# A change to a kernel

A Trainium2 kernel in raw Bass. Each change is traced through the code before it is run; then its result is given, and at the end why.

## The inputs

From the reference program:

~~~python
kernel_name = 'mk_metaformer_d2_conv_nchw128_r4_c515b0'
~~~

The reference program's inputs, by name, type and shape:

~~~text
x: float32 [4, 32, 28, 28]
L0_conv_w_shift1: float32 [32, 32, 1, 1]
L0_conv_w_add1: float32 [32, 32, 1, 1]
L0_conv_bn1_gamma: float32 [32]
L0_conv_bn1_beta: float32 [32]
L0_conv_bn1_mean: float32 [32]
L0_conv_bn1_var: float32 [32]
L0_conv_w_shift2: float32 [32, 32, 3, 3]
L0_conv_w_add2: float32 [32, 32, 3, 3]
L0_conv_bn2_gamma: float32 [32]
L0_conv_bn2_beta: float32 [32]
L0_conv_bn2_mean: float32 [32]
L0_conv_bn2_var: float32 [32]
L0_ffn_ffn_w1: float32 [33, 19, 32, 128]
L0_ffn_ffn_b1: float32 [33, 19, 128]
L0_ffn_ffn_w2: float32 [33, 19, 128, 32]
L0_ffn_ffn_b2: float32 [33, 19, 32]
L0_ffn_wq: float32 [33, 19, 32, 32]
L0_ffn_wk: float32 [33, 19, 32, 32]
L0_ffn_wv: float32 [33, 19, 32, 32]
L0_ffn_wo: float32 [33, 19, 32, 32]
L0_ffn_attn_mask: bool [33, 19]
L0_ffn_ffn_mask: bool [33, 19]
L1_conv_w1: float32 [32, 32, 3, 3]
L1_conv_b1: float32 [32]
L1_conv_w2: float32 [32, 32, 3, 3]
L1_conv_b2: float32 [32]
L1_conv_s_in: float32 [1]
L1_conv_s_a1: float32 [1]
L1_conv_s_a2: float32 [1]
L1_ffn_sigma: float32 [16]
L1_ffn_phi: float32 [1024, 16]
L1_ffn_M_u: float32 [4, 3, 32, 32]
L1_ffn_M_phi_plus: float32 [4, 16, 32, 32]
L1_ffn_M_phi_minus: float32 [4, 16, 32, 32]
L1_ffn_log_weights: float32 [4]
L1_ffn_gumbel: float32 [4]
~~~

## The kernel

This version passes the check below. Parts that the changes do not touch are left out, as marked.

~~~python
from contextlib import ExitStack, contextmanager
import concourse.bass as bass
from concourse import mybir
F32 = mybir.dt.float32
BF16 = mybir.dt.bfloat16
I32 = mybir.dt.int32
U32 = mybir.dt.uint32
U8 = mybir.dt.uint8
ALU = mybir.AluOpType
ACT = mybir.ActivationFunctionType
AX = mybir.AxisListType
ds = bass.ds
P = 128
NIMG, C, SIDE = 4, 32, 28
T = SIDE * SIDE
QU = T // 4
HT = T // 2
HROWS = SIDE // 2
PS_ = SIDE + 2
PADF = 904
NB, NOPS, HID = 33, 19, 128
STEPS = (3, 4, 3)
WARM = dict(inputs=6, means=4, squares=2, deviations=4, choice=8, weights=8, exponentials=2, sums=2, copies=11, evictions=3, relus=4, values=3)
SHORT = 7
OPW = 1024
QT, NQ = 112, 7
NK = 16
NPH = T // 2
QC, Q0 = (4 * QT, 3 * QT), (0, 4 * QT)
PR = 4
ADDS = (5, 4)
ADDED = (0, 5, 9)
LE, LO = NPH + 127, NPH + 128
MAGIC = 12582912.0
SCALE = float(C) ** -0.5
SEGS = [(0, 49, 3), (49, 98, 2), (98, 196, 1), (196, 392, 0)]
PC = dict(g=0, be=2, mu=4, va=6, cb=8, sc=10, lw=13, gu=17, sg=21, n=25)
_c, CC = 0, {}
for _n, _w in (("bones", 128), ("vsel", 32), ("spread", 512), ("eps5", 1), ("eps6", 1), ("head", 0), ("ident", 128), ("nident", 128), ("sel1", 256), ("sel2", 256), ("corr", 128),
               ("perm", 128), ("zero", 128), ("ones", 128), ("dsel", 128), ("dmask", 1),
               ("iota", 4), ("blk4", NB), ("opw", NOPS)):
    CC[_n] = _c
    _c += _w
CC["n"] = _c
def on_scalar(c8, cg=0):
    return c8 in (1, 4, 6)
RG = 5
CQ = 8
NG = CQ + 9 * CQ
ON_ACT = [on_scalar(g % CQ) for g in range(NG)]
ACT_UPTO = [sum(ON_ACT[:g]) for g in range(NG + 1)]
DVE_UPTO = [g - a for g, a in enumerate(ACT_UPTO)]
@contextmanager
def active_steps(e, code):
    assert STEPS[0] * STEPS[1] * STEPS[2] >= NB
    with e.Fori(0, STEPS[0]):
        with e.If(e.snap(code, min_val=0, max_val=4 * NB + 7) > 0):
            with e.Fori(0, STEPS[1]):
                with e.If(e.snap(code, min_val=0, max_val=4 * NB + 7) > 0):
                    with e.Fori(0, STEPS[2]):
                        c = e.snap(code, min_val=0, max_val=4 * NB + 7)
# ... lines 62 to 66 left out
def build(nc, x, par, con, ws1, wa1c, wa1r, ws2, wa2c, wa2r, amt, fmt, fwa, fwb, aw,
          cw1, cw2, phe, pho, mpp, mpm, mu, out):
    with ExitStack() as ctx:
        def sb(name, shape, dt=F32):
            return ctx.enter_context(nc.sbuf_tensor(name, shape, dt))
        def sem(name):
            return ctx.enter_context(nc.semaphore(name))
        PS = ctx.enter_context(nc.psum_tensor("PS", [P, 8, 512], F32))
        X = sb("X", [P, T]); XN = sb("XN", [P, T])
        TMP = sb("TMP", [P, NIMG * PS_ * PS_])
        XC, SQ, SD, RS = (TMP[:, n * T:n * T + T] for n in range(4))
        SDC = sb("SDC", [P, QU]); RSC = sb("RSC", [P, QU]); Y1 = sb("Y1", [P, T])
        H1P = sb("H1P", [P, PADF]); S2P = sb("S2P", [P, PADF])
        Y2R = TMP[:, :].rearrange("p (b t) -> p b t", b=NIMG)
        X1 = sb("X1", [P, T]); HSUM = sb("H", [P, PS_ * SIDE]); H = HSUM[:, 0:T]
        pool_ = sb("pool_", [P, 2 * NQ * T + NK * (NPH + 1)])
        RING = pool_[:, 0:RG * NIMG * T].rearrange("p (n b t) -> p n b t", n=RG, b=NIMG)
        arena = pool_[:, 0:2 * NQ * T]
        HO = pool_[:, 2 * NQ * T:].rearrange("p (k t) -> p k t", k=NK)
        HIDT = arena[:, 0:4 * T].rearrange("p (n t) -> p n t", n=8)
        UEV = arena[:, 0:4 * T].rearrange("p (n t) -> p n t", n=8)
        HE = sb("HE", [P, NK, NPH])
        QZ = sb("QZ", [P, 4, T])
        Y1R = QZ
        PAR = sb("PAR", [P, PC["n"]]); CON = sb("CON", [P, CC["n"]])
        WS1 = sb("WS1", [P, P]); DMK = sb("DMK", [P, 1]); CORRN = sb("CORRN", [P, C])
        WA1 = sb("WA1", [P, CQ]); WA1R = sb("WA1R", [P, C])
        WS2 = sb("WS2", [P, 9, P]); WA2 = sb("WA2", [P, 9 * CQ]); WA2R = sb("WA2R", [P, 9 * C])
        BN = sb("BN", [P, 24])
        AMT = sb("AMT", [P, NOPS * NB], U8); FMT = sb("FMT", [P, NOPS * NB], U8)
        AMF = HSUM[:, 0:NOPS * NB]; KEYT = sb("KEYT", [P, NOPS * NB])
        LOOK = sb("LOOK", [P, NOPS * NB]); NEXT = sb("NEXT", [P, NOPS]); CAND = sb("CAND", [P, NOPS]); MX8 = sb("MX8", [P, 8])
        KMAX = sb("KMAX", [P, 1]); PREV = sb("PREV", [P, 1])
        KINT = sb("KINT", [P, 1], I32); PINT = sb("PINT", [P, 1], I32)
        W1R = sb("W1R", [P, HID + 1]); W2S = sb("W2S", [P, C + 1])
        B2C = sb("B2C", [P, 1])
        B1S = W2S[:, C:C + 1]; B2S = W1R[:, HID:HID + 1]
        W4R = sb("W4R", [P, 4, C])
        VT = sb("VT", [P, NIMG, NQ * C])
        TOPS = sb("TOPS", [P, NQ, NIMG]); REST = sb("REST", [P, NQ, NIMG])
        MB = sb("MB", [P, NQ, P], BF16); MROW = sb("MROW", [P, T], BF16)
        IDB = sb("IDB", [P, QT], BF16); MINUS = sb("MINUS", [P, QT], BF16)
        CEN = sb("CEN", [P, P])
        XS9 = Y1
        UT = WS2[:, 0:8, :]
        KEYS = Y1; QT_ = QZ[:, 0, :]
        NUM = RS; DEN = SD
        PT = arena[:, 0:PR * NIMG * QC[0]].rearrange("p (n b t) -> p n b t", n=PR, b=NIMG)
        RISE = arena[:, 0:2 * NIMG * HT].rearrange("p (n b t) -> p n b t", n=2, b=NIMG)
        APART = arena[:, 8 * HT:9 * HT]
        ACC = arena[:, PR * NIMG * QC[0]:(PR + 1) * NIMG * QC[0]].rearrange("p (b t) -> p b t", b=NIMG)
        CW1 = sb("CW1", [P, 9 * P]); CW2 = sb("CW2", [P, 9 * P])
        CQ1 = sb("CQ1", [P, 9 * P], BF16); CQ2 = sb("CQ2", [P, 9 * P], BF16)
        XQP = H1P[:, 0:PADF // 2].bitcast(BF16); HQP = H1P[:, PADF // 2:PADF].bitcast(BF16)
        WS1N = CQ2[:, 0:2 * C].bitcast(F32)
        WS2N = CQ1[:, 0:9 * 2 * C].bitcast(F32).rearrange("p (k m) -> p k m", k=9)
        NMG = sb("NMG", [P, 1])
        WMX = sb("WMX", [P, 2]); WRW = sb("WRW", [P, 2]); QS = sb("QS", [P, 24])
        MPP = sb("MPP", [P, 4, P]); MPM = sb("MPM", [P, 4, P]); MSC = sb("MSC", [P, 4, P])
        ASEG = sb("ASEG", [P, 2, 4, P]); MUR = sb("MUR", [P, 4, 96]); MUS = sb("MUS", [P, 4, 96])
        MUL = sb("MUL", [P, 4, C]); ULAG = QZ
        WSM = sb("WSM", [P, 48]); WIX = sb("WIX", [P, 8], U32)
        UPZ = CW1[:, 0:2 + 1024]
        URV = CW2[:, 0:1024]
        def con_(name, w=None, rows=P):
            a = CC[name]
            return CON[0:rows, a:a + (w or P)]
        def par_(name, i=0, w=1):
            return PAR[:, PC[name] + i:PC[name] + i + w]
        def half(ap, h):
            return ap[:, h * HT:(h + 1) * HT]
        def quarter(ap, q):
            return ap[:, q * QU:(q + 1) * QU]
        def rows(ap, h, dh=0, dw=0):
            v = ap[:, 0:PS_ * PS_].rearrange("p (a b) -> p a b", a=PS_)
            return v[:, h * HROWS + dh:h * HROWS + dh + HROWS, dw:dw + SIDE]
        def bank(b, w=HT, rows_=slice(0, P)):
            return PS[rows_, b, 0:w]
        def window(tap):
            v = Y2R.rearrange("p b (r c) -> p b r c", r=PS_)
            return v[:, :, tap // 3:tap // 3 + SIDE, tap % 3:tap % 3 + SIDE]
        def inner(b0, h, n=2):
            v = Y2R.rearrange("p b (r c) -> p b r c", r=PS_)
            return v[:, b0:b0 + n, 1 + h * HROWS:1 + h * HROWS + HROWS, 1:1 + SIDE]
        def grid(ap):
            return ap.rearrange("p (a b) -> p a b", b=SIDE)
        SEL = {True: con_("sel1", 256).rearrange("p (c m) -> p c m", c=CQ),
               False: con_("sel2", 256).rearrange("p (c m) -> p c m", c=CQ)}
        def by_image(src, n, c0=0, w=None):
            return [(slice(32 * b, 32 * b + 32), bass.AP(src.tensor, c0 + 8 * n * b, [[32 * n, 4], [n, 8], [1, w or n]])) for b in range(NIMG)]
        s = {n: sem(n) for n in (
            "sp_woke idle_src corr_in ws_rep x_low_in x_in par_in con_in wa1_in w_a_in sum_in mask_in ws2_in cw_in strip_in mst_in "
            "cen_ready ln_mean ln_cent ln_sq ln_var ln_sd ln_rs ln_bc ln_out con_mean con_head "
            "bn_sd bn_ready bn_chain pads zeroed c1_done y1_ready y1_dve ring_free dve_unit act_unit adder_done "
            "h1_ready c2_done y2_ready s2_done s2_ready xs9_ready xs9_chain h2_ready x1_tmp x1_ready "
            "key_chain key_ready row_done decided "
            "ffn_wa ffn_wb att_w ffn_h1 hid_act hid_dve ffn_out ffn_h bias_kept att_proj keys_done q_done v_proj v_done "
            "sc_rise sc_done rise_out top_go st_done top_step top_split top_rows row_act row_dve exp_done acc_done den_done pv_done num_out den_out att_scaled att_wo att_h "
            "wmx_part wmx_rows wmx_row wmx_bc q_sc q_chain cq_chain cq_done x2_ready q_xin cc_done cv_relu cv_q x3_ready x3_sum "
            "wexp w_fill w_soft u_mixed w_chain sg_ready d_chain d_ready lags_in ut_done ut_ready urv_ready u_done uev_act uev_dve mix_done y_ready stored"
        ).split()}
        ctx.enter_context(nc.allow_non_contiguous_dma("weights' rows are short"))
        block = ctx.enter_context(nc.Block())
        @block.sync
        def _(sp):
            sp.dma_start(half(X, 0), half(x, 0)).then_inc(s["x_in"], 16)
            for q, rows_ in by_image(par, PC["n"], 0, PC["cb"]):
                sp.dma_start(PAR[q, 0:PC["cb"]], rows_).then_inc(s["par_in"], 16)
            sp.dma_start(PAR[:, PC["cb"]:], par[:, PC["cb"]:]).then_inc(s["par_in"], 16)
            sp.dma_start(WS1N, bass.AP(ws1.tensor, 0, [[C * P + C, NIMG], [P, C], [1, C]])).then_inc(s["wa1_in"], 16)
            sp.dma_start(WA1[:, :], bass.AP(wa1c.tensor, 0, [[CQ, 4], [C, C], [1, CQ]])).then_inc(s["wa1_in"], 16)
            for b in range(NIMG):
                for g in range(4):
                    sp.dma_start(WS2N[32 * b + 8 * g:32 * b + 8 * g + 8, :, :],
                                 bass.AP(ws2.tensor, (32 * g + 8 * b) * 9 * P + C * b, [[9 * P, 8], [P, 9], [1, C]])).then_inc(s["ws2_in"], 16)
            for q, rows_ in by_image(con, CC["n"], CC["dmask"], 1):
                sp.dma_start(DMK[q, :], rows_).then_inc(s["sum_in"], 16)
            for q, rows_ in by_image(wa1r, C):
                sp.dma_start(WA1R[q, :], rows_).then_inc(s["sum_in"], 16)
            for q, rows_ in by_image(wa2r, 9 * C):
                sp.dma_start(WA2R[q, :], rows_).then_inc(s["sum_in"], 16)
            for q in range(4):
                sp.dma_start(WA2[32 * q:32 * q + 32, :], bass.AP(wa2c.tensor, CQ * q, [[9 * C, C], [C, 9], [1, CQ]])).then_inc(s["w_a_in"], 16)
            sp.dma_start(AMT[0:1, :], amt).then_inc(s["mask_in"], 16)
            sp.dma_start(FMT[0:1, :], fmt).then_inc(s["mask_in"], 16)
            sp.dma_start(HE[:, :, :], bass.AP(phe.tensor, 0, [[1, P], [LE, NK], [1, NPH]])).then_inc(s["strip_in"], 16)
            sp.wait_ge(s["adder_done"], 2)
            sp.dma_start(HO[:, :, :], bass.AP(pho.tensor, 0, [[1, P], [LO, NK], [1, NPH + 1]])).then_inc(s["strip_in"], 16)
            code = sp.alloc_register("sp_code"); which = sp.alloc_register("sp_which")
            raw = sp.alloc_register("sp_raw")
            chosen = sp.alloc_register("sp_chosen")
            def fetch():
                sp.load(raw, KINT[0:1, 0:1], bass_reorder=False)
                sp.reg_mov(code, sp.snap(raw) & (OPW - 1))
                c = sp.snap(code, min_val=0, max_val=4 * NB + 7)
                op = NOPS - (sp.snap(raw, min_val=0, max_val=(NOPS + 1) * OPW - 1) >> OPW.bit_length() - 1)
                sp.reg_mov(which, (NB - (c >> 2)) * NOPS + op)
                w = sp.snap(which, min_val=0, max_val=NB * NOPS - 1)
                with sp.If((c & 1) > 0):
                    sp.dma_start(W4R[:, :, :].rearrange("p i m -> p (i m)"),
                                 aw[ds(w, 1), :, :].broadcast_to([NIMG, C, 4 * C])).then_inc(s["att_w"], 16)
                    sp.nop()
                with sp.If((c & 2) > 0):
                    sp.dma_start(W1R[:, :],
                                 fwa[ds(w, 1), :, :].broadcast_to([NIMG, C, HID + 1])).then_inc(s["ffn_wa"], 16)
                    sp.dma_start(W2S[:, :], fwb[ds(w, 1), :, :].rearrange("a h d -> (a h) d")).then_inc(s["ffn_wb"], 16)
                    sp.nop()
            sp.wait_ge(s["decided"], 1)
            fetch()
            sp.reg_mov(chosen, 1)
            with active_steps(sp, code):
                n = sp.snap(chosen, min_val=1, max_val=NB)
                sp.wait_ge(s["decided"], n + 1)
                sp.sem_inc(s["sp_woke"], 1)
                sp.reg_add(chosen, chosen, 1)
                fetch()
            sp.wait_ge(s["ln_out"], 8)
            for b in range(NIMG):
                for lag in range(3):
                    sp.dma_start(ULAG[32 * lag:32 * lag + 32, b, :], UPZ[32 * b:32 * b + 32, 2 - lag:2 - lag + T]).then_inc(s["lags_in"], 16)
            sp.wait_ge(s["y_ready"], 2)
            sp.dma_start(out, Y1[:, :]).then_inc(s["stored"], 16)
            sp.wait_ge(s["stored"], 16)
        @block.gpsimd
        def _(g):
            hd = CC["head"]
            g.dma_start(CON[:, 0:QU], con[:, 0:QU]).then_inc(s["con_mean"], 16)
            g.dma_start(CON[:, QU:hd], con[:, QU:hd]).then_inc(s["con_head"], 16)
            g.dma_start(CON[:, hd:], con[:, hd:]).then_inc(s["con_in"], 16)
            g.memset(H1P[:, :], 0.0).then_inc(s["pads"], 1)
            g.memset(S2P[:, :], 0.0).then_inc(s["pads"], 1)
            g.wait_ge(s["wa1_in"], 32)
            g.tensor_copy(WS1[:, :].rearrange("p (n m) -> p n m", n=4),
                          WS1N.unsqueeze(1).to_broadcast([P, 4, C])).then_inc(s["ws_rep"], 1)
            g.wait_ge(s["con_in"], 16)
            g.tensor_copy(CORRN[0:C, :].rearrange("p (a c) -> p a c", a=4),
                          con_("corr").rearrange("p (a b c) -> p a b c", a=4, b=NIMG)[0:C, :, 0, :]).then_inc(s["corr_in"], 1)
            g.dma_start(MPP[:, :, :], mpp).then_inc(s["mst_in"], 16)
            g.dma_start(MPM[:, :, :], mpm).then_inc(s["mst_in"], 16)
            for b in range(NIMG):
                g.dma_start(MUR[32 * b:32 * b + 32, :, :], mu).then_inc(s["mst_in"], 16)
            g.dma_start(CW1[:, :], cw1).then_inc(s["cw_in"], 16)
            g.dma_start(CW2[:, :], cw2).then_inc(s["cw_in"], 16)
            g.wait_ge(s["ws2_in"], 256)
# ... lines 251 to 255 left out
            g.memset(MINUS[:, :], -1.0).then_inc(s["zeroed"], 1)
            g.tensor_copy(IDB[:, :], con_("ident", QT)).then_inc(s["zeroed"], 1)
            g.tensor_tensor(CEN[:, :], con_("ident"), con_("bones"), ALU.subtract).then_inc(s["cen_ready"], 1)
            g.wait_ge(s["ln_out"], 2)
            edge = Y2R.rearrange("p b (r c) -> p b r c", r=PS_)
# ... lines 261 to 265 left out
            g.memset(UPZ, 0.0).then_inc(s["zeroed"], 1)
            g.memset(URV, 0.0).then_inc(s["zeroed"], 1)
        @block.scalar
        def _(a):
            def norm(k, eps):
                for h in range(2):
                    if k == 0:
                        a.wait_ge(s["ln_cent"], h + 1)
                    else:
                        a.wait_ge(s["ln_mean"], 2 * k + h + 1)
                    a.activation(half(SQ, h), half(XC, h) if k == 0 else bank(h), ACT.Square).then_inc(s["ln_sq"], 1)
                a.wait_ge(s["ln_var"], k + 1)
                a.activation(SDC[:, :], bank(2, QU), ACT.Sqrt, bias=con_(eps, 1)).then_inc(s["ln_sd"], 1)
            a.dma_start(half(X, 1), half(x, 1)).then_inc(s["x_low_in"], 16)
            a.wait_ge(s["con_head"], 16)
            a.activation(WSM[:, 44:45], con_("eps6", 1), ACT.Sqrt)
            norm(0, "eps6")
            a.wait_ge(s["par_in"], 80)
            a.activation(BN[:, 0:2], par_("va", 0, 2), ACT.Sqrt, bias=con_("eps5", 1)).then_inc(s["bn_sd"], 1)
            a.activation(WSM[:, 36:40], par_("sg", 0, 4), ACT.Sqrt).then_inc(s["sg_ready"], 1)
            a.wait_ge(s["sg_ready"], 1)
            a.activation(WSM[:, 40:44], WSM[:, 36:40], ACT.Sqrt).then_inc(s["sg_ready"], 1)
            a.wait_ge(s["w_chain"], 2)
            a.activation(WSM[:, 8:12], WSM[:, 4:8], ACT.Exp, accum_out=WSM[:, 12:13]).then_inc(s["wexp"], 1)
            a.activation(WSM[:, 44:45], con_("eps6", 1), ACT.Sqrt)
            for h in range(2):
                a.wait_ge(s["c1_done"], h + 1)
# ... lines 293 to 315 left out
            for n in range(9 * CQ):
                g = CQ + n
                if n == CQ:
                    for h in range(2):
                        a.wait_ge(s["s2_done"], h + 1)
                        a.activation(rows(S2P, h, 1, 1), grid(bank(4 + h)), ACT.Copy).then_inc(s["s2_ready"], 1)
                if n == 52:
                    a.wait_ge(s["u_mixed"], 4)
                    for lag in range(3):
                        q = slice(32 * lag, 32 * lag + 32)
                        a.activation(MUL[q, :, :], MUS[q, :, C * lag:C * lag + C], ACT.Copy).then_inc(s["d_ready"], 1)
                if n in (63, 66):
                    i = (n - 63) // 3
# ... lines 329 to 339 left out
            code = a.alloc_register("a_code"); na = a.alloc_register("a_na"); nf = a.alloc_register("a_nf")
            a.load(code, KINT[0:1, 0:1], bass_reorder=False)
            a.reg_mov(code, a.snap(code) & (OPW - 1))
            a.reg_mov(na, 0); a.reg_mov(nf, 0)
            chosen = a.alloc_register("a_chosen")
            a.reg_mov(chosen, 1)
            with active_steps(a, code) as c:
                with a.If((c & 1) > 0):
                    k = a.snap(na, min_val=0, max_val=NB)
                    for h in range(2):
                        a.wait_ge(s["att_proj"], k * 4 + (2 * h + 1))
                        a.activation(half(QT_, h), bank(h), ACT.Copy).then_inc(s["q_done"], 1)
                    a.activation(WSM[:, 44:45], con_("eps6", 1), ACT.Exp)
                    for j in range(NQ):
                        a.wait_ge(s["sc_rise"], k * 7 + (j + 1))
# ... lines 355 to 361 left out
                    def sums_out(ch):
                        a.wait_ge(s["pv_done"], k * 14 + (NQ * ch + NQ))
                        a.activation(NUM[:, Q0[ch]:Q0[ch] + QC[ch]], bank(6, QC[ch]), ACT.Copy).then_inc(s["num_out"], 1)
                    for st in range(2 * NQ):
                        ch = st // NQ
                        for pair in range(2):
                            u = 2 * st + pair
                            a.wait_ge(s["st_done"], k * 28 + (u + 1))
                            if st >= PR:
                                a.wait_ge(s["pv_done"], k * 14 + (st - PR + 1))
                                was, at = (st - PR) // NQ, (st - PR) % NQ
                                if at <= ADDS[was]:
                                    a.wait_ge(s["acc_done"], k * ADDED[2] + (ADDED[was] + max(at, 1)))
                            a.activation(PT[0:QT, st % PR, 2 * pair:2 * pair + 2, 0:QC[ch]],
                                         PS[0:QT, 2 * (u % 3):2 * (u % 3) + 2, 0:QC[ch]], ACT.Exp, scale=SCALE).then_inc(s["exp_done"], 1)
# ... lines 377 to 382 left out
                with a.If((c & 2) > 0):
                    k = a.snap(nf, min_val=0, max_val=NB)
                    a.activation(WSM[:, 44:45], con_("eps6", 1), ACT.Relu)
                    a.wait_ge(s["ffn_wa"], k * 16 + 16)
                    a.wait_ge(s["ffn_wb"], k * 16 + 16)
# ... lines 388 to 397 left out
                a.reg_add(chosen, chosen, 1)
                a.load(code, KINT[0:1, 0:1], bass_reorder=False)
                a.reg_mov(code, a.snap(code) & (OPW - 1))
            a.activation(WSM[:, 44:45], con_("eps6", 1), ACT.Sqrt)
            norm(2, "eps6")
            for i in range(2):
# ... lines 404 to 409 left out
            for h in range(2):
                a.wait_ge(s["ln_out"], 6 + h + 1)
                lo = h * HT
                a.activation(URV[:, 1024 - lo - HT:1024 - lo], UPZ[:, 2 + lo + HT - 1:2 + lo - 1:-1],
                             ACT.Copy).then_inc(s["urv_ready"], 1)
            a.wait_ge(s["ut_done"], 1)
            a.activation(UT[:, 0:4, :], PS[:, 4, 0:512].rearrange("p (i m) -> p i m", i=4), ACT.Copy).then_inc(s["ut_ready"], 1)
            for u in range(0, 64, 2):
                a.wait_ge(s["u_done"], u + 1)
                if u >= 8:
                    a.wait_ge(s["mix_done"], u // 4 - 1)
                a.activation(UEV[:, u % 8, :], bank(u % 6), ACT.Copy).then_inc(s["uev_act"], 1)
        @block.vector
        def _(v):
            nln = 0
            nb = 1
            def bl(ins):
                nonlocal nb
                nb += 1
                ins.then_inc(s["bn_chain"], 1)
                v.wait_ge(s["bn_chain"], nb)
            def batch_norms():
                v.wait_ge(s["sum_in"], 16 * 12)
                v.tensor_reduce(BN[:, 2:3], WA1R[:, :], AX.X, ALU.add)
                bl(v.tensor_reduce(BN[:, 3:4], WA2R[:, :], AX.X, ALU.add))
                v.wait_ge(s["bn_sd"], 1)
                bl(v.reciprocal(BN[:, 4:6], BN[:, 0:2]))
                bl(v.tensor_tensor(BN[:, 6:8], BN[:, 4:6], par_("g", 0, 2), ALU.mult))
                v.tensor_scalar(BN[:, 8:10], BN[:, 6:8], -1.0, None, ALU.mult)
                v.wait_ge(s["con_in"], 16)
                bl(v.scalar_tensor_tensor(BN[:, 12:14], BN[:, 2:4], DMK[:, 0:1], par_("mu", 0, 2), ALU.mult, ALU.subtract))
                bl(v.tensor_tensor(BN[:, 14:16], BN[:, 12:14], BN[:, 6:8], ALU.mult))
                v.tensor_tensor(BN[:, 10:12], BN[:, 14:16], par_("be", 0, 2), ALU.add).then_inc(s["bn_ready"], 1)
# ... lines 443 to 460 left out
            def wl(ins):
                nonlocal nw
                nw += 1
                ins.then_inc(s["w_chain"], 1)
                v.wait_ge(s["w_chain"], nw)
            def gates():
                v.wait_ge(s["par_in"], 80)
                wl(v.tensor_tensor(WSM[:, 0:4], par_("lw", 0, 4), par_("gu", 0, 4), ALU.add))
                v.tensor_reduce(WSM[:, 13:14], WSM[:, 0:4], AX.X, ALU.max).then_inc(s["bn_chain"], 1)
                v.wait_ge(s["bn_chain"], 1)
                wl(v.tensor_scalar(WSM[:, 4:8], WSM[:, 0:4], WSM[:, 13:14], None, ALU.subtract))
            v.memset(XC[:, 0:QU], 0.0).then_inc(s["idle_src"], 1)
            v.memset(NMG[:, :], -MAGIC)
            v.memset(WSM[:, 16:24], -1.0).then_inc(s["w_fill"], 1)
            v.wait_ge(s["x_in"], 16)
            v.wait_ge(s["x_low_in"], 16)
# ... lines 477 to 490 left out
            v.wait_ge(s["cw_in"], 32)
            v.tensor_reduce(WMX[:, 0:1], CW1[:, :], AX.X, ALU.max, apply_absolute_value=True).then_inc(s["wmx_part"], 1)
            v.tensor_reduce(WMX[:, 1:2], CW2[:, :], AX.X, ALU.max, apply_absolute_value=True).then_inc(s["wmx_part"], 1)
            b4 = con_("blk4", NB, 1).unsqueeze(1).to_broadcast([1, NOPS, NB])
            kt = KEYT[0:1, :].rearrange("p (o b) -> p o b", o=NOPS)
            lk = LOOK[0:1, :].rearrange("p (o b) -> p o b", o=NOPS)
            def look_ahead():
                v.tensor_tensor(lk, b4, PREV[0:1, :].unsqueeze(2).to_broadcast([1, NOPS, NB]), ALU.is_lt)
                v.drain()
                v.tensor_tensor(lk, lk, kt, ALU.mult)
                v.drain()
                v.tensor_reduce(NEXT[0:1, :], lk, AX.X, ALU.max)
                v.drain()
                v.tensor_tensor(NEXT[0:1, :], NEXT[0:1, :], con_("opw", NOPS, 1), ALU.add)
                v.drain()
            def past():
                v.tensor_single_scalar(PINT[0:1, :], KINT[0:1, :], OPW - 4, ALU.bitwise_and)
                v.drain()
                v.tensor_copy(PREV[0:1, :], PINT[0:1, :])
                v.drain()
            v.wait_ge(s["wexp"], 1)
            v.wait_ge(s["w_fill"], 1)
            v.wait_ge(s["con_in"], 16)
            wl(v.reciprocal(WSM[:, 14:15], WSM[:, 12:13]))
# ... lines 515 to 519 left out
            wl(v.tensor_tensor(WSM[:, 32:36], WSM[:, 28:32], WSM[:, 16:20], ALU.subtract))
            v.tensor_tensor(WSM[:, 24:28], WSM[:, 32:36], WSM[:, 16:20], ALU.add).then_inc(s["w_soft"], 1)
            nq = 0
            def ql(ins):
                nonlocal nq
                nq += 1
                ins.then_inc(s["q_chain"], 1)
                v.wait_ge(s["q_chain"], nq)
            def widest():
                v.wait_ge(s["wmx_rows"], 1)
                v.tensor_reduce(WRW[0:1, :], PS[0:1, 0, 0:256].rearrange("p (a b) -> p a b", a=2), AX.X, ALU.max).then_inc(s["wmx_row"], 1)
            def scales():
                v.wait_ge(s["wmx_bc"], 1)
                ql(v.tensor_scalar(QS[:, 0:2], PS[:, 1, 0:2], 1.0 / 127.0, None, ALU.mult))
                v.reciprocal(QS[:, 2:4], QS[:, 0:2]).then_inc(s["q_sc"], 1)
                ql(v.reciprocal(QS[:, 4:7], par_("sc", 0, 3)))
                ql(v.tensor_tensor(QS[:, 8:10], QS[:, 0:2], par_("sc", 0, 2), ALU.mult))
                ql(v.reciprocal(QS[:, 12:14], QS[:, 8:10]))
                ql(v.tensor_tensor(QS[:, 14:16], par_("cb", 0, 2), QS[:, 12:14], ALU.mult))
# ... lines 539 to 541 left out
            def box(step):
                if step == 0:
                    v.wait_ge(s["s2_ready"], 2)
                    v.tensor_tensor(hs, y2[:, :, 0:SIDE], y2[:, :, 1:1 + SIDE], ALU.add).then_inc(s["xs9_chain"], 1)
                else:
                    v.wait_ge(s["xs9_chain"], step)
                if step == 1:
                    v.tensor_tensor(hs, hs, y2[:, :, 2:2 + SIDE], ALU.add).then_inc(s["xs9_chain"], 1)
                if step == 2:
                    v.tensor_tensor(xs, hs[:, 0:SIDE, :], hs[:, 1:1 + SIDE, :], ALU.add).then_inc(s["xs9_chain"], 1)
                if step == 3:
                    v.tensor_tensor(xs, xs, hs[:, 2:2 + SIDE, :], ALU.add).then_inc(s["xs9_ready"], 1)
            nd = 0
            def dl(ins):
                nonlocal nd
                nd += 1
                ins.then_inc(s["d_chain"], 1)
            def mixers(par_i, step):
                v.wait_ge(s["d_chain"], nd)
                if step == 0:
                    v.wait_ge(s["mst_in"], 16 * 6)
                    dl(v.tensor_tensor(MSC[:, :, :], MPP[:, :, :], MPM[:, :, :], (ALU.add, ALU.subtract)[par_i]))
                if step == 1:
                    v.wait_ge(s["sg_ready"], 2)
                    for i in range(4):
                        m = MSC[:, i, :].rearrange("p (g e) -> p g e", g=4)
# ... lines 568 to 574 left out
            def u_mixers(i):
                v.wait_ge(s["u_mixed"], i)
                if i == 0:
                    v.tensor_scalar(MUS[:, 0, :], MUR[:, 0, :], WSM[:, 24:25], None, ALU.mult).then_inc(s["u_mixed"], 1)
                else:
                    v.scalar_tensor_tensor(MUS[:, i, :], MUR[:, i, :], WSM[:, 24 + i:25 + i], MUS[:, i - 1, :],
                                           ALU.mult, ALU.add).then_inc(s["u_mixed"], 1)
            def quantised(i, step):
                src = (CW1, CW2)[i]
                if step == 0:
                    v.wait_ge(s["q_sc"], 1)
                    v.tensor_scalar(src[:, :], src[:, :], QS[:, 2 + i:3 + i], -128.0, ALU.mult, ALU.max).then_inc(s["cq_chain"], 1)
                if step == 1:
                    v.wait_ge(s["cq_chain"], 2 * i + 1)
                    v.tensor_scalar(src[:, :], src[:, :], 127.0, MAGIC, ALU.min, ALU.add).then_inc(s["cq_chain"], 1)
            def biases():
                ql(v.tensor_scalar(QS[:, 14:16], QS[:, 14:16], -2.0 ** 31, 2.0 ** 31, ALU.max, ALU.min))
                ql(v.tensor_scalar(QS[:, 16:18], QS[:, 14:16], MAGIC, -MAGIC, ALU.add, ALU.add))
                ql(v.tensor_tensor(QS[:, 18:20], QS[:, 14:16], QS[:, 14:16], ALU.mult))
                ql(v.tensor_scalar(QS[:, 18:20], QS[:, 18:20], 2.0 ** 44, None, ALU.is_lt))
                ql(v.tensor_tensor(QS[:, 16:18], QS[:, 16:18], QS[:, 14:16], ALU.subtract))
                ql(v.tensor_tensor(QS[:, 16:18], QS[:, 16:18], QS[:, 18:20], ALU.mult))
                ql(v.tensor_tensor(QS[:, 16:18], QS[:, 16:18], QS[:, 14:16], ALU.add))
                ql(v.tensor_tensor(QS[:, 10:12], QS[:, 16:18], QS[:, 8:10], ALU.mult))
            v.wait_ge(s["mask_in"], 32)
            nk = 0
            def kl(ins):
                nonlocal nk
                nk += 1
                ins.then_inc(s["key_chain"], 1)
                v.wait_ge(s["key_chain"], nk)
# ... lines 606 to 655 left out
            def decide(count):
                v.wait_ge(s["row_done"], count)
                row = PS[0:1, 6, 0:NOPS]
                v.tensor_reduce(KMAX[0:1, :], row, AX.X, ALU.max)
                v.drain()
                v.scalar_tensor_tensor(CAND[0:1, :], row, KMAX[0:1, :], NEXT[0:1, :], ALU.is_equal, ALU.mult)
                v.drain()
                v.tensor_reduce(KMAX[0:1, :], CAND[0:1, :], AX.X, ALU.max)
                v.drain()
                v.tensor_copy(KINT[0:1, :], KMAX[0:1, :]).then_inc(s["decided"], 1)
                v.drain()
            def residual():
                v.tensor_tensor(X[:, :], X1[:, :], H[:, :], ALU.add).then_inc(s["x2_ready"], 1)
# ... lines 669 to 707 left out
                    def added(ch, i):
                        st, w = NQ * ch + i, QC[ch]
                        v.wait_ge(s["exp_done"], k * 28 + (2 * st + 2))
                        if i > 1:
                            v.wait_ge(s["acc_done"], k * ADDED[2] + (ADDED[ch] + i - 1))
                        v.tensor_tensor(ACC[0:QT, :, 0:w], PT[0:QT, (st - 1) % PR, :, 0:w] if i == 1 else ACC[0:QT, :, 0:w],
                                        PT[0:QT, st % PR, :, 0:w], ALU.add).then_inc(s["acc_done"], 1)
# ... lines 715 to 749 left out
            def hold(src, recip, low, high, tmp):
                ql(v.tensor_scalar(tmp, src, recip, low, ALU.mult, ALU.max))
                ql(v.tensor_scalar(tmp, tmp, high, MAGIC, ALU.min, ALU.add))
# ... lines 753 to 765 left out
            def summed():
                v.wait_ge(s["x3_ready"], 2)
                v.tensor_tensor(X1[:, :], X[:, :], RS[:, :], ALU.add).then_inc(s["x3_sum"], 1)
            v.wait_ge(s["zeroed"], 5)
            norm(3, X1, lambda h: UPZ[:, 2 + h * HT:2 + (h + 1) * HT], None, summed)
            v.wait_ge(s["ut_done"], 2)
            v.tensor_copy(UT[:, 4:8, :], PS[:, 5, 0:512].rearrange("p (i m) -> p i m", i=4)).then_inc(s["ut_ready"], 1)
            for u in range(1, 64, 2):
                v.wait_ge(s["u_done"], u + 1)
                if u >= 8:
                    v.wait_ge(s["mix_done"], u // 4 - 1)
                v.tensor_copy(UEV[:, u % 8, :], bank(u % 6)).then_inc(s["uev_dve"], 1)
            v.wait_ge(s["mix_done"], 16)
            v.wait_ge(s["x3_sum"], 1)
            x3 = X1[:, :].rearrange("p (t a) -> p t a", a=2)
            y = Y1[:, :].rearrange("p (t a) -> p t a", a=2)
            for a2 in range(2):
                v.tensor_tensor(y[:, :, a2], x3[:, :, a2], bank(6 + a2), ALU.add).then_inc(s["y_ready"], 1)
        @block.tensor
        def _(t):
            def mm(out_, lhsT, rhs, start=True, stop=True):
                return t.matmul(out_, lhsT, rhs, start=start, stop=stop, skip_group_check=True)
            def keep_warm(n, src=CON, b=3):
                for _ in range(n):
                    mm(bank(b, QU), src[:, 0:P], src[:, 0:QU])
            def bridge(b=3):
                mm(bank(b, 1), con_("ident"), CON[:, 0:1])
            def spread(h, to):
                for q in (2 * h, 2 * h + 1):
                    last = mm(PS[:, to + h, QU * (q % 2):QU * (q % 2) + QU], con_("spread", 512)[:, P * q:P * q + P], RSC[:, :])
                return last
            def norm(k, src, ready=None, summed=None):
                if k == 1:
                    t.wait_ge(s["cen_ready"], 1)
                for h in range(2):
                    if k == 0:
                        t.wait_ge(s["x_low_in" if h else "x_in"], 16)
                    if ready:
                        t.wait_ge(s[ready], h + 1)
# ... lines 805 to 825 left out
            for h in range(2):
# ... lines 827 to 830 left out
                last.then_inc(s["c1_done"], 1)
            def group(g, fresh=False):
                t.wait_ge(s["dve_unit"], DVE_UPTO[g + 1])
                t.wait_ge(s["act_unit"], ACT_UPTO[g + 1])
                for h in range(2):
                    for b in range(NIMG):
                        last = mm(PS[32 * b:32 * b + 32, 6 + h, 0:HT], SEL[ON_ACT[g]][:, g % CQ, :], half(RING[:, g % RG, b, :], h), fresh, False)
                last.then_inc(s["ring_free"], 1)
# ... lines 839 to 844 left out
            for h in range(2):
                for b in range(NIMG):
                    mm(PS[32 * b:32 * b + 32, 6 + h, 0:HT], CORRN[0:C, :], half(Y1R[0:C, b, :], h), True, False)
            for g in range(CQ):
                group(g)
# ... lines 850 to 867 left out
            for n in range(9 * CQ):
                if n == 8:
                    t.wait_ge(s["wmx_part"], 2)
                    for i in range(2):
                        last = mm(PS[0:1, 0, 128 * i:128 * i + 128], WMX[:, i:i + 1], con_("ident"))
                    last.then_inc(s["wmx_rows"], 1)
                if n == 26:
                    t.wait_ge(s["wmx_row"], 1)
                    mm(PS[:, 1, 0:2], con_("ones", P, 1), WRW[0:1, :]).then_inc(s["wmx_bc"], 1)
                group(CQ + n, n == 0)
            t.wait_ge(s["xs9_ready"], 1)
            for h in range(2):
                last = mm(bank(6 + h), con_("ident"), half(XS9, h), False, False)
            last.then_inc(s["adder_done"], 1)
            keep_warm(WARM["relus"])
            norm(1, X1, "x1_ready")
            t.wait_ge(s["ln_out"], 3)
            def token_row():
                mm(PS[0:1, 6, 0:32], H[:, 0:1], con_("ident", 32)).then_inc(s["row_done"], 1)
                keep_warm(WARM["choice"])
            token_row()
            t.wait_ge(s["decided"], 1)
            code = t.alloc_register("t_code"); na = t.alloc_register("t_na"); nf = t.alloc_register("t_nf")
            t.load(code, KINT[0:1, 0:1], bass_reorder=False)
            t.reg_mov(code, t.snap(code) & (OPW - 1))
            t.reg_mov(na, 0); t.reg_mov(nf, 0)
            chosen = t.alloc_register("t_chosen")
            t.reg_mov(chosen, 1)
            with active_steps(t, code) as c:
                keep_warm(WARM["weights"])
                with t.If((c & 1) > 0):
# ... lines 899 to 909 left out
                    def against(j, b, h):
                        q = slice(32 * b, 32 * b + 32)
                        return mm(PS[0:QT, 4 - 4 * h + b, 0:HT], QT_[q, QT * j:QT * j + QT], half(KEYS, 0)[q] if h else APART[q, :])
                    def rises(j):
                        if j:
                            t.wait_ge(s["rise_out"], k * 7 + j)
                        else:
                            t.wait_ge(s["q_done"], k * 2 + 1)
                            t.wait_ge(s["keys_done"], k * 3 + 2)
                        for b in range(NIMG):
                            last = against(j, b, 0)
                        last.then_inc(s["sc_rise"], 1)
                    def values():
                        t.wait_ge(s["rise_out"], k * 7 + NQ)
                        bridge(4)
                        for j in range(NQ):
                            for b in range(NIMG):
                                q = slice(32 * b, 32 * b + 32)
                                last = mm(PS[0:QT, 4 + b, C * j:C * j + C], H[q, QT * j:QT * j + QT], W4R[q, 2, :])
                        last.then_inc(s["v_proj"], 1)
# ... lines 930 to 951 left out
                    def scores(st):
                        ch, i = st // NQ, st % NQ
                        for b in range(NIMG):
# ... lines 955 to 957 left out
                            q = slice(32 * b, 32 * b + 32)
                            mm(PS[0:QT, 2 * (u % 3) + b % 2, 0:QC[ch]], KEYS[q, QT * i:QT * i + QT], QT_[q, Q0[ch]:Q0[ch] + QC[ch]], True, False)
                        if st == 0:
                            t.wait_ge(s["row_act"], k + 1)
                        if st == NQ:
                            t.wait_ge(s["row_dve"], k + 1)
                        for b in range(NIMG):
                            u = 2 * st + b // 2
                            q = slice(32 * b, 32 * b + 32)
                            last = mm(PS[0:QT, 2 * (u % 3) + b % 2, 0:QC[ch]], MINUS[q, :], MROW[q, Q0[ch]:Q0[ch] + QC[ch]], False, True)
                            if b % 2:
                                last.then_inc(s["st_done"], 1)
                    def weigh(st):
# ... lines 971 to 977 left out
                        def sums(of, start, stop):
                            for b in range(NIMG):
                                last = mm(bank(7, QC[ch], slice(32 * b, 32 * b + 32)), con_("ones", C, QT), of[0:QT, b, 0:QC[ch]], start, stop)
                            return last
                        if i > ADDS[ch]:
                            sums(PT[:, st % PR, :, :], i == ADDS[ch] + 1, False)
                        if i == NQ - 1:
                            t.wait_ge(s["acc_done"], k * ADDED[2] + ADDED[ch + 1])
                            sums(ACC, False, True).then_inc(s["den_done"], 1)
                        for b in range(NIMG):
                            last = mm(bank(6, QC[ch], slice(32 * b, 32 * b + 32)), VT[0:QT, b, C * i:C * i + C],
# ... lines 989 to 1028 left out
                t.reg_add(chosen, chosen, 1)
                t.load(code, KINT[0:1, 0:1], bass_reorder=False)
                t.reg_mov(code, t.snap(code) & (OPW - 1))
            n = t.snap(chosen, min_val=1, max_val=NB + 1)
            t.wait_ge(s["x2_ready"], n)
            norm(2, X)
            t.wait_ge(s["cq_done"], 2)
            for i, (w, src) in enumerate(((CQ1, XQP), (CQ2, HQP))):
                for h in range(2):
                    for tap in range(9):
                        if h == 0 and tap in (0, 6):
                            t.wait_ge(s["cv_q" if i else "q_xin"], tap // 6 + 1)
                        last = mm(grid(bank(4 + h)), w[:, P * tap:P * tap + P], rows(src, h, tap // 3, tap % 3), tap == 0, tap == 8)
                    last.then_inc(s["cc_done"], 1)
                if i == 0:
                    t.wait_ge(s["ln_out"], 6)
                    for h in range(2):
                        mm(bank(h), CEN[:, :], half(X, h), True, False)
            norm(3, X, "x3_ready", RS)
            t.wait_ge(s["ln_out"], 8)
            def direct(a2):
                for lo, hi, sgm in SEGS:
                    for b in range(NIMG):
                        last = mm(PS[32 * b:32 * b + 32, 6 + a2, lo:hi], MUL[0:96, sgm, :],
                                  ULAG[0:96, b, a2 + 2 * lo:a2 + 2 * hi - 1:2], False, False)
                return last
            t.wait_ge(s["urv_ready"], 2)
            for c in range(2):
                for i in range(4):
                    a0 = 1024 - 255 - c - 256 * i
                    last = mm(PS[:, 4 + c, P * i:P * i + P], URV[:, a0:a0 + 255:2], con_("ident"))
                last.then_inc(s["ut_done"], 1)
            t.wait_ge(s["ut_ready"], 2)
            t.wait_ge(s["strip_in"], 32)
            def filtered(u):
                grp, b = u // 4, u % 4
                g, a2, odd = grp // 4, (grp // 2) % 2, grp % 2
                c = a2 ^ odd
                if u >= 6:
                    t.wait_ge(s["uev_act" if u % 2 == 0 else "uev_dve"], (u - 6) // 2 + 1)
                for i in range(4):
                    n = NPH - P * i
                    for kk in range(4):
                        k = 4 * g + kk
                        if not odd:
                            m = HE[:, k, 0:n]
                        else:
                            m = HO[:, k, 1:1 + n] if a2 else HO[:, k, 0:n]
                        last = mm(PS[32 * kk:32 * kk + 32, u % 6, P * i:NPH], UT[:, 4 * c + i, 32 * b:32 * b + 32], m,
                                  i == 0, i == 3)
                last.then_inc(s["u_done"], 1)
            def mixed(grp):
                g, a2, odd = grp // 4, (grp // 2) % 2, grp % 2
                t.wait_ge(s["uev_act"], 2 * grp + 2)
                t.wait_ge(s["uev_dve"], 2 * grp + 2)
                for lo, hi, sgm in SEGS:
                    for b in range(4):
                        last = mm(PS[32 * b:32 * b + 32, 6 + a2, lo:hi], ASEG[:, odd, sgm, 32 * g:32 * g + 32],
                                  UEV[:, (4 * grp + b) % 8, lo:hi], grp in (0, 2) and lo == 0, False)
                last.then_inc(s["mix_done"], 1)
            for grp in range(16):
                for b in range(4):
                    filtered(4 * grp + b)
                if grp:
                    mixed(grp - 1)
                if grp == 12:
                    t.wait_ge(s["d_ready"], 3)
                    t.wait_ge(s["lags_in"], 192)
                    direct(0)
                    direct(1)
            mixed(15)
def _constants():
    import numpy as np
    con = np.zeros((P, CC["n"]), np.float32)
    p = np.arange(P)
    con[:, CC["ident"]:CC["ident"] + P] = np.eye(P)
    con[:, CC["nident"]:CC["nident"] + P] = -np.eye(P)
    con[:, CC["bones"]:CC["bones"] + P] = (p[:, None] // 32 == p[None, :] // 32) / 32.0
    for c8 in range(8):
        for b in range(4):
            con[32 * b:32 * b + 32, CC["sel1"] + 32 * c8 + 8 * b + c8] = 1.0
            con[32 * b:32 * b + 32, CC["sel2"] + 32 * c8 + 8 * b + c8] = 2.0
    for r in range(P):
        cg, b, c8 = r // 32, (r // 8) % 4, r % 8
        if not on_scalar(c8, cg):
            con[32 * b:32 * b + 32, CC["corr"] + r] = -1.0
            con[r, CC["dmask"]] = 1.0
        con[r, CC["perm"] + 32 * b + 8 * cg + c8] = 1.0
    con[:, CC["ones"]:CC["ones"] + P] = 1.0
    for b in range(NIMG):
# ... lines 1119 to 1127 left out
    con[:, CC["blk4"]:CC["blk4"] + NB] = 4.0 * (NB - np.arange(NB))
    return con
def _diag(w):
    import numpy as np
    z = np.zeros((NIMG, C, w.shape[1], NIMG, C), w.dtype)
    for b in range(NIMG):
        z[b, :, :, b, :] = w
    return z.reshape(P, w.shape[1], P)
def _layout(i):
    import numpy as np
    co_of_r = np.array([8 * (r // 32) + r % 8 for r in range(P)])
    img_of_r = np.array([(r // 8) % 4 for r in range(P)])
    co_of_bc = np.tile(np.arange(C), NIMG)
# ... lines 1141 to 1155 left out
    phi = i["L1_ffn_phi"][:T]
    phe = np.zeros((NK, LE), np.float32)
    pho = np.zeros((NK, LO), np.float32)
    phe[:, 127:] = phi[0::2].T
    pho[:, 128:] = phi[1::2].T
    def mst(m):
        return m.reshape(4, 4, 4, C, C).transpose(2, 3, 0, 1, 4).reshape(P, 4, P)
    def conv(w):
        return _diag(w.reshape(C, C, 9).transpose(1, 2, 0)).reshape(P, 9 * P)
    return {
        "x": i["x"].reshape(P, T), "par": par, "con": _constants(),
        "ws1": _diag(i["L0_conv_w_shift1"].reshape(C, 1, C).transpose(2, 1, 0)).reshape(P, P),
        "wa1c": np.tile(i["L0_conv_w_add1"].reshape(C, C).T, (NIMG, 1)),
        "wa1r": i["L0_conv_w_add1"].reshape(C, C)[co_of_r],
        "ws2": ws2r,
        "wa2c": np.tile(wa2.transpose(1, 2, 0).reshape(C, 9 * C), (NIMG, 1)),
# ... lines 1172 to 1176 left out
        "aw": np.concatenate([i[f"L0_ffn_{n}"].reshape(-1, C, C) for n in ("wq", "wk", "wv", "wo")], 2),
        "cw1": conv(i["L1_conv_w1"]), "cw2": conv(i["L1_conv_w2"]), "phe": phe, "pho": pho,
        "mpp": mst(i["L1_ffn_M_phi_plus"]), "mpm": mst(i["L1_ffn_M_phi_minus"]),
        "mu": i["L1_ffn_M_u"].transpose(2, 0, 1, 3).reshape(C, 4, 96),
    }
def kernel(**inputs):
    import numpy as np
    import concourse.bacc as bacc
    from concourse.bass_utils import run_bass_kernel_spmd
    arrays = {k: np.ascontiguousarray(v) for k, v in _layout({k: np.asarray(v) for k, v in inputs.items()}).items()}
    nc = bacc.Bacc("TRN2", target_bir_lowering=False, num_devices=1)
    args = [nc.dram_tensor(f"in_{n}", a.shape, mybir.dt.from_np(a.dtype), kind="ExternalInput").ap() for n, a in arrays.items()]
    out = nc.dram_tensor("out_y", (P, T), F32, kind="ExternalOutput").ap()
    build(nc, *args, out)
    r = run_bass_kernel_spmd(nc, [{f"in_{n}": a for n, a in arrays.items()}], core_ids=[0])
    return r.results[0]["out_y"].reshape(NIMG, C, SIDE, SIDE)
~~~

## The check

Each version is built for the chip and then run in the instruction-level simulator with its race detector on. The run must end, and the outputs must be finite and agree with the reference within bounds. A version can fail by a data race, a semaphore race, a deadlock, NaN or inf, wrong values, a read of memory that it has not written, or a refusal by the build. The simulator fills memory that was never written with NaN and refuses most reads of bytes that still belong to an earlier tile.

## Change 1, to the kernel above

~~~diff
--- before.py
+++ after.py
@@ -31,6 +31,7 @@
 ADDS = (5, 4)
 ADDED = (0, 5, 9)
 LE, LO = NPH + 127, NPH + 128
+SWN, SWK = NPH - P, 13
 MAGIC = 12582912.0
 SCALE = float(C) ** -0.5
 SEGS = [(0, 49, 3), (49, 98, 2), (98, 196, 1), (196, 392, 0)]
@@ -109,6 +110,9 @@
         CEN = sb("CEN", [P, P])
         XS9 = Y1
         UT = WS2[:, 0:8, :]
+        SWE = arena[:, 4 * T:4 * T + NK * SWN].rearrange("p (k t) -> p k t", k=NK)
+        SWO = arena[:, 4 * T + NK * SWN:4 * T + NK * SWN + SWK * (SWN + 1)].rearrange("p (k t) -> p k t", k=SWK)
+        SWP = S2P[:, 0:(NK - SWK) * (SWN + 1)].rearrange("p (k t) -> p k t", k=NK - SWK)
         KEYS = Y1; QT_ = QZ[:, 0, :]
         NUM = RS; DEN = SD
         PT = arena[:, 0:PR * NIMG * QC[0]].rearrange("p (n b t) -> p n b t", n=PR, b=NIMG)
@@ -163,7 +167,7 @@
             "ffn_wa ffn_wb att_w ffn_h1 hid_act hid_dve ffn_out ffn_h bias_kept att_proj keys_done q_done v_proj v_done "
             "sc_rise sc_done rise_out top_go st_done top_step top_split top_rows row_act row_dve exp_done acc_done den_done pv_done num_out den_out att_scaled att_wo att_h "
             "wmx_part wmx_rows wmx_row wmx_bc q_sc q_chain cq_chain cq_done x2_ready q_xin cc_done cv_relu cv_q x3_ready x3_sum "
-            "wexp w_fill w_soft u_mixed w_chain sg_ready d_chain d_ready lags_in ut_done ut_ready urv_ready u_done uev_act uev_dve mix_done y_ready stored"
+            "wexp w_fill w_soft u_mixed w_chain sg_ready d_chain d_ready lags_in sw_in ut_done ut_ready urv_ready u_done uev_act uev_dve mix_done y_ready stored"
         ).split()}
         ctx.enter_context(nc.allow_non_contiguous_dma("weights' rows are short"))
         block = ctx.enter_context(nc.Block())
@@ -220,6 +224,11 @@
                 sp.sem_inc(s["sp_woke"], 1)
                 sp.reg_add(chosen, chosen, 1)
                 fetch()
+            for q, at in ((0, 64), (64, 0)):
+                sp.dma_start(SWE[q:q + 64, :, :], bass.AP(phe.tensor, at, [[1, 64], [LE, NK], [1, SWN]])).then_inc(s["sw_in"], 16)
+            for q, at in ((0, 64), (64, 0)):
+                sp.dma_start(SWO[q:q + 64, :, :], bass.AP(pho.tensor, at, [[1, 64], [LO, SWK], [1, SWN + 1]])).then_inc(s["sw_in"], 16)
+                sp.dma_start(SWP[q:q + 64, :, :], bass.AP(pho.tensor, SWK * LO + at, [[1, 64], [LO, NK - SWK], [1, SWN + 1]])).then_inc(s["sw_in"], 16)
             sp.wait_ge(s["ln_out"], 8)
             for b in range(NIMG):
                 for lag in range(3):
@@ -1056,27 +1065,53 @@
             for c in range(2):
                 for i in range(4):
                     a0 = 1024 - 255 - c - 256 * i
-                    last = mm(PS[:, 4 + c, P * i:P * i + P], URV[:, a0:a0 + 255:2], con_("ident"))
+                    if i == 1:
+                        mm(PS[0:64, 4 + c, P:2 * P], URV[:, a0 + P:a0 + P + 127:2], con_("ident"))
+                        last = mm(PS[64:128, 4 + c, P:2 * P], URV[:, a0:a0 + 127:2], con_("ident"))
+                    else:
+                        last = mm(PS[:, 4 + c, P * i:P * i + P], URV[:, a0:a0 + 255:2], con_("ident"))
                 last.then_inc(s["ut_done"], 1)
             t.wait_ge(s["ut_ready"], 2)
             t.wait_ge(s["strip_in"], 32)
-            def filtered(u):
-                grp, b = u // 4, u % 4
+            t.wait_ge(s["sw_in"], 96)
+            def filtered(u0):
+                grp = u0 // 4
                 g, a2, odd = grp // 4, (grp // 2) % 2, grp % 2
                 c = a2 ^ odd
-                if u >= 6:
-                    t.wait_ge(s["uev_act" if u % 2 == 0 else "uev_dve"], (u - 6) // 2 + 1)
-                for i in range(4):
-                    n = NPH - P * i
+                off = odd * a2
+                def plain(k):
+                    return HO[:, k, off:] if odd else HE[:, k, :]
+                def turned_half(k):
+                    if not odd:
+                        return SWE[:, k, :]
+                    return (SWO[:, k, off:] if k < SWK else SWP[:, k - SWK, off:])
+                def upper(u, start):
                     for kk in range(4):
-                        k = 4 * g + kk
-                        if not odd:
-                            m = HE[:, k, 0:n]
-                        else:
-                            m = HO[:, k, 1:1 + n] if a2 else HO[:, k, 0:n]
-                        last = mm(PS[32 * kk:32 * kk + 32, u % 6, P * i:NPH], UT[:, 4 * c + i, 32 * b:32 * b + 32], m,
-                                  i == 0, i == 3)
-                last.then_inc(s["u_done"], 1)
+                        mm(PS[32 * kk:32 * kk + 32, u % 6, 0:64], UT[64:128, 4 * c, 32 * (u % 4):32 * (u % 4) + 32],
+                           plain(4 * g + kk)[64:128, 0:64], start, False)
+                def lower(u, start):
+                    for kk in range(4):
+                        last = mm(PS[32 * kk:32 * kk + 32, u % 6, P:P + 64], UT[0:64, 4 * c + 1, 32 * (u % 4):32 * (u % 4) + 32],
+                                  turned_half(4 * g + kk)[0:64, 0:64], start, False)
+                    return last
+                def whole(u):
+                    for i in range(4):
+                        skip = 64 if i < 2 else 0
+                        n = NPH - P * i
+                        for kk in range(4):
+                            k = 4 * g + kk
+                            last = mm(PS[32 * kk:32 * kk + 32, u % 6, P * i + skip:NPH], UT[:, 4 * c + i, 32 * (u % 4):32 * (u % 4) + 32],
+                                      (turned_half(k) if i == 1 else plain(k))[:, skip:n], False, False)
+                    return last
+                for u in (u0, u0 + 1):
+                    if u >= 6:
+                        t.wait_ge(s["uev_act" if u % 2 == 0 else "uev_dve"], (u - 6) // 2 + 1)
+                upper(u0, True)
+                lower(u0 + 1, True)
+                whole(u0)
+                upper(u0 + 1, False)
+                lower(u0, False).then_inc(s["u_done"], 1)
+                whole(u0 + 1).then_inc(s["u_done"], 1)
             def mixed(grp):
                 g, a2, odd = grp // 4, (grp // 2) % 2, grp % 2
                 t.wait_ge(s["uev_act"], 2 * grp + 2)
@@ -1087,8 +1122,8 @@
                                   UEV[:, (4 * grp + b) % 8, lo:hi], grp in (0, 2) and lo == 0, False)
                 last.then_inc(s["mix_done"], 1)
             for grp in range(16):
-                for b in range(4):
-                    filtered(4 * grp + b)
+                filtered(4 * grp)
+                filtered(4 * grp + 2)
                 if grp:
                     mixed(grp - 1)
                 if grp == 12:
~~~

### Trace

1. The diff in order.
 - Constants: `SWN = 392 - 128 = 264`, `SWK = 13`.
 - Views: `SWE` and `SWO` in `arena` above `4 * T`; `SWP` in `S2P`.
 - Semaphore: `sw_in` is added.
 - SP: six DMAs after the step loop, before the `ln_out` 8 wait, into SWE, SWO and SWP.
 - PE: the transpose for i == 1 into banks 4 and 5 is split into two 64-row halves placed the other way round.
 - PE: a `sw_in` 96 wait; `filtered` takes a pair of u, with `upper`, `lower` and `whole` on banks `u % 6`; start/stop flags and `u_done` increments move.
 - The driver loop calls `filtered(4 * grp)` and `filtered(4 * grp + 2)`.

2. Do the views fit? `arena` has 2*7*784 = 10976 words. SWE is 3136 to 3136+16*264 = 7360. SWO is 7360 to 7360+13*265 = 10805, which is below 10976. SWP needs 3*265 = 795 of S2P's 904. HO starts at 10976 and UEV ends at 3136, so neither overlaps. No SBUF is added.

3. Who last used those bytes? RING covers words 0 to 15680, PT 0 to 7168, ACC 7168 to 8960, APART 3136 to 3528. RING was drained before `adder_done` reached 2, which SP waits on before the HO load. For PT, ACC and APART the question is whether the new DMAs can land while the last attention step still reads. SP leaves the loop only after `sp.wait_ge(s["decided"], n + 1)` for that step. `decide` waits on `row_done`, which PE puts on `mm(PS[0:1, 6, 0:32], H[:, 0:1], ...)`.

4. Could that row be taken early in the step, since token 0 lies in the first chunk? The place of the in-loop call is left out. What is printed is that `fetch` starts the W4R DMA directly after `decided`, with no other wait, so `decided` is already SP's release for weights that attention reads. The PT reads of the second chunk feed the values that the output projection needs, and the Trainium skill says matmuls start and complete in program order. Nothing printed shows a row taken before the chunk ends; this is the residual doubt.

5. S2P: its pads are memset by gpsimd, its interior is written by ACT at n == CQ, and `box` reads it on DVE, leading to `xs9_ready`, then `adder_done`, then the norms and `decided`. The quantised conv uses XQP and HQP, both in H1P. No printed later line names S2P, so the SWP DMA follows its users.

6. DMA counts and bounds. The first loop has two DMAs, the second four: 6*16 = 96, the value PE waits for. The largest phe index is 64+63+15*519+263 = 8175 of 8304; within a row 390 < 519. For pho the largest is 15*520+64+63+264 = 8191 of 8320. All words of the three views are written over 128 partitions. The Trainium skill says only the full increment total shows that several DMAs on one semaphore have landed; 96 is that total.

7. Is the swap consistent? HE[p,k,t] = phe[k, p+t]; SWE partition q < 64 starts at 64+q, and q ≥ 64 at q-64. The transposes put `URV[:, a0 + P:a0 + P + 127:2]`, 64 columns, on partitions 0-63; those are old rows 64 to 127. Partitions 64-127 get old rows 0 to 63. Stationary and moving operands are therefore permuted alike for i == 1. For c = 1, a0 = 512 and the last index is 512+128+126 = 766 < 1024. Each start=True clears bits, not data, and these transposes do not accumulate, so bank 4+c keeps its other blocks.

8. Are the dropped products zero? For i = 0 and t < 64, the even strip is phi[0::2][p+t-127], nonzero only for p ≥ 64; odd with off 0 needs p+t ≥ 128, off 1 needs p+t ≥ 127. All are inside rows 64:128. `lower` is the same for i = 1, whose old rows 64:128 now sit on 0:64. This relies on the leading zeros, printed as `phe[:, 127:] =` and `pho[:, 128:] =` over np.zeros.

9. Widths in `whole`: i = 0 writes 64:392 from 64:392 (328); i = 1 writes 192:392 from 64:264 (200), SWO with off 1 having exactly 264; i = 2 writes 256:392 (136); i = 3 writes 384:392 (8). For k = 13 to 15 SWP index 0 to 2 is used. Operand pairs start on equal partitions, 64 with 64 and 0 with 0.

10. Flags for u0: `upper(u0, True)` clears the bits of each quadrant of its bank and writes 0:64. `whole` i = 0 overwrites 64:392, i = 1 to 3 add, and `lower(u0, False)` adds at 128:192. For u0+1: `lower(True)` clears and writes 128:192, `upper(False)` overwrites 0:64 because its bits are clear, then `whole` adds at 128:192 and overwrites the rest of 64:392. Each kk owns its quadrant, so no clear hits another's sum. The missing stop=True has no effect on the chip by the Trainium skill, and group checks are skipped.

11. Can two row tiles hit one bank at once? The neighbours are upper(u0) on rows 64-127 with lower(u0+1) on rows 0-63: for u0 = 4, banks 4 and 5. Then upper(u0+1) and lower(u0): banks 5 and 4. Between the uses of one bank by opposite halves stands `whole`, which occupies all rows. So adjacent half-row matmuls target different banks.

12. Waits. u0 = 0 has none. u0 = 6 waits uev_act 1 and uev_dve 1, releasing banks 0 and 1. u0 = 14 waits for evictions of 8 and 9, which need `mix_done` 1; mixed(0) was issued after group 1. u0 = 62 waits for 56 and 57, needing mix_done 13; mixed(13) was issued after group 14, making 14. No cycle. `u_done` becomes u0+1 on the last matmul of `lower(u0)`, the final writer of bank u0, and u0+2 on `whole(u0+1)`; evictions wait u+1. While ACT reads bank u0, PE writes bank u0+1.

13. Weighing: no certain fault is found. The riskiest access is the SWE/SWO DMA over PT and ACC; the `decided` wait in each SP loop trip orders it, subject to the unseen call in step 4. The forecast is that the version passes.

Verdict before the run: it passes the check (chance of passing: 85 in 100).

### Result

The version failed with a data race.

~~~text
PsumBankConflict: PSUM bank conflict (core 0): PE WRITE(PS) and the earlier PE WRITE(PS) both use PSUM bank 1, partitions 0-31, and nothing orders them: the earlier instruction is PE instruction #1282 and engine PE is only synchronized with PE instructions through #1277. PSUM collision: two Tensor Engine matmuls from different row tiles (stationary operands at SBUF partitions 0 and 64, tiling mode 64x32) write the same PSUM bank quadrant (partitions 0-31 and 0-31) without ordering. The PE array runs different row tiles of one tiling mode concurrently; on trn2 this is NRT error 1004 (PSUM_COLLISION) at 4 or more fp32 columns per matmul and silently wrong sums at 1-2 columns.
Prior Instruction I-3554 :  PE Matmult out=[dt.float32@PS_set+640:[[4096, 32], [1, 64]]] in=[dt.float32@pool__set+3136:[[17264, 64], [1, 64]], dt.float32@WS2_set+160:[[1152, 64], [1, 32]]] start_tensor_calc=True stop_tensor_calc=False tile_size=(64, 32) tile_position=(0, 0) 
Current Instruction I-3574 :  PE Matmult out=[dt.float32@PS_set+512:[[4096, 32], [1, 64]]] in=[dt.float32@HE_set+401408:[[6272, 64], [1, 64]], dt.float32@WS2_set+73760:[[1152, 64], [1, 32]]] start_tensor_calc=False stop_tensor_calc=False tile_size=(64, 32) tile_position=(64, 0) 
~~~

## Trying a fix

The message pairs two writes of bank 1, partitions 0-31. I-3554 is the first matmul of `lower(u0 + 1, True)` for `u0 = 0`, rows 0-63. I-3574, twenty instructions on (4 of `lower`, 16 of `whole(u0)`), opens `upper(u0 + 1, False)`, rows 64-127. Step 11 took `whole(u0)` between them as order, but it writes bank 0 and PE is synchronized only through #1277, before prior #1282. The split in `filtered` set this off. `upper(u0)` and `lower(u0, False)` have the same gap in bank 0. A repair that keeps the half rows and their banks needs a completion wait or an explicit drain between the half-row phases. One increment on the last matmul of `lower(u0 + 1, True)` also covers the earlier `upper(u0)`; waiting after `whole(u0)` protects both banks and keeps the paired halves.

~~~diff
--- before.py
+++ after.py
@@ -168,5 +168,5 @@
             "sc_rise sc_done rise_out top_go st_done top_step top_split top_rows row_act row_dve exp_done acc_done den_done pv_done num_out den_out att_scaled att_wo att_h "
             "wmx_part wmx_rows wmx_row wmx_bc q_sc q_chain cq_chain cq_done x2_ready q_xin cc_done cv_relu cv_q x3_ready x3_sum "
-            "wexp w_fill w_soft u_mixed w_chain sg_ready d_chain d_ready lags_in sw_in ut_done ut_ready urv_ready u_done uev_act uev_dve mix_done y_ready stored"
+            "wexp w_fill w_soft u_mixed w_chain sg_ready d_chain d_ready lags_in sw_in ut_done ut_ready urv_ready half_done u_done uev_act uev_dve mix_done y_ready stored"
         ).split()}
         ctx.enter_context(nc.allow_non_contiguous_dma("weights' rows are short"))
@@ -1108,6 +1108,7 @@
                         t.wait_ge(s["uev_act" if u % 2 == 0 else "uev_dve"], (u - 6) // 2 + 1)
                 upper(u0, True)
-                lower(u0 + 1, True)
+                lower(u0 + 1, True).then_inc(s["half_done"], 1)
                 whole(u0)
+                t.wait_ge(s["half_done"], u0 // 2 + 1)
                 upper(u0 + 1, False)
                 lower(u0, False).then_inc(s["u_done"], 1)
~~~

Each pair adds one increment, and pair `u0` waits for `u0 // 2 + 1`, so the 32 pairs count exactly and the increment always precedes its wait. Both opposite-half writes then follow completed ones. Reuse of a bank six units later is ordered through `u_done` and `uev_act` or `uev_dve`. The semaphore is one more of the 256 on the core, of which some are reserved. Remaining risk is a later conflict between full-row and half-row matmuls, or wrong values, which the early stop may have hidden. Chance of passing: 88 in 100.

The patched version passed the check.

The patched version passed, which confirms that one completion wait orders both half-row pairs in each call; no race or wrong value showed behind it. It was not run on a chip. The patch cures the fault and keeps the swapped halves and the pairing. It gives up only the freedom to start `upper(u0 + 1, False)` before `lower(u0 + 1, True)` has completed. No other printed place needs mending.

## Why change 1 failed

The rule comes from the message and, through AWS's guide, from the Trainium skill's PSUM page: different row tiles may not access one bank at the same time, and software must synchronise them. Disjoint columns do not help. Before the change each matmul of `filtered` took all 128 rows of `UT`, so the writers of a bank shared one row tile.

Whether a chip would collide is unclear: the skill's tensor page has matmuls starting and completing in program order, and sixteen full-height ones intervene.

The trace in hindsight. Step 11 went wrong. It asked the right question, then closed it with "Between the uses of one bank by opposite halves stands `whole`, which occupies all rows." It assumed that intervening full-height matmuls count as ordering. The PSUM page leaves the ordering between row tiles to software, and the checker did not take `whole` for it. Below the `wait_ge` lines on `uev_act` and `uev_dve` at the head of `filtered`, which the reported call skips because its `u` is below 6, the failing version has no wait until the function ends. Listing each bank's writers by row half gives two pairs per call, one in each bank; the patched version orders both with its one wait.

Its comparison of adjacent half-row matmuls holds, since their banks do differ. Step 13 then named the DMA over PT and ACC as the riskiest access and passed over this one. Steps 6 and 9 hold.

To carry over. When a change splits matmuls into row halves, list for each PSUM bank and quadrant the writers that are different row tiles of one tiling mode, here rows 0-63 and rows 64-127. Order them with a completion wait even if other matmuls stand in between, or give them separate banks. A full-height matmul is not such a tile: the patched version passed with no wait between `upper(u0, True)` and `whole(u0)`, which write the same bank.
